# A change to a kernel

A Trainium2 kernel in Tile for eight cores. Each change is traced through the code before it is run; then its result is given, and at the end why.

## The inputs

From the reference program:

~~~python
kernel_name = 'mk_perceiver_d1_seqx_r4_b5b664'
~~~

The reference program's inputs, by name, type and shape, before any split over the cores:

~~~text
x: bfloat16 [64, 64, 256]
ctx_768: bfloat16 [64, 256, 192]
L0_xattn_Wq: bfloat16 [256, 512]
L0_xattn_Wk: bfloat16 [192, 512]
L0_xattn_Wv: bfloat16 [192, 512]
L0_xattn_Wo: bfloat16 [512, 256]
L0_xattn_bo: bfloat16 [256]
L0_attn_Wq: bfloat16 [256, 256]
L0_attn_bq: bfloat16 [256]
L0_attn_Wk: bfloat16 [256, 256]
L0_attn_bk: bfloat16 [256]
L0_attn_Wv: bfloat16 [256, 256]
L0_attn_bv: bfloat16 [256]
L0_attn_Wo: bfloat16 [256, 256]
L0_attn_bo: bfloat16 [256]
L0_attn_rw: bfloat16 [16, 16, 64]
L0_ffn_router_w: bfloat16 [256, 8]
L0_ffn_w_in: bfloat16 [8, 256, 256]
L0_ffn_b_in: bfloat16 [8, 256]
L0_ffn_w_out: bfloat16 [8, 256, 256]
L0_ffn_b_out: bfloat16 [8, 256]
~~~

## The kernel

This version passes the check below. Lines that stand in the diff are not repeated here, as marked.

~~~python
import concourse.bass as bass
import concourse.tile as tile
from concourse import libnrt, mybir
F32 = mybir.dt.float32
BF16 = mybir.dt.bfloat16
ALU = mybir.AluOpType
ACTF = mybir.ActivationFunctionType
# ... lines 8 to 14 stand in the diff
    return {"x": (_CORES, None, None), "ctx_768": (_CORES, None, None)}
def kernel(tc, ins, outs):
    nc = tc.nc
    out = outs[0]
    V, S, G, P, D = nc.vector, nc.scalar, nc.gpsimd, nc.tensor, nc.sync
    with (
        tc.sbuf_pool(name="const", bufs=1) as cst,
        tc.sbuf_pool(name="work", bufs=2) as wk,
# ... lines 23 to 64 stand in the diff
        D.dma_start(out=bin_b[:], in_=ins["L0_ffn_b_in"][:, :].rearrange("e (m p) -> p e m", p=128), allow_slow_non_contiguous=True)
        bout = cst.tile([8, 256], BF16, name="bout")
# ... lines 67 to 298 stand in the diff
                                 qp[:, pr % 4, pr // 4, tt * 128 + bb * 64 : tt * 128 + bb * 64 + 64], kvbd[t][:, bb, pr, :],
                                 start=True, stop=True)
                nv = n_ps[:, 0:272].rearrange("p (h e) -> p h e", h=16)
                rn = wk.tile([128, 16], F32, tag="rn", name="rn")
                V.tensor_scalar(out=rn[:], in0=nv[:, :, 16], scalar1=1e-6, scalar2=None, op0=ALU.add)
# ... lines 304 to 370 stand in the diff
            for arm in tc.SwitchCoreId([ET.Pool, ET.SP], n=128):
                rank = arm.logical % 8
                root = libnrt.PhysicalAddress.from_phys(
                    libnrt.logical_to_physical_core_id(arm.logical - rank, 0))
                if rank:
                    mask = libnrt.get_dma_mask_from_physical(arm.pa.phys, root.phys)
                    for t in range(NT):
                        cc.remote_dma(gath[:, t, rank - 1, :], osb[t][:], remote_sem=cc.sems[t],
                                      pid=root.pnc, routing_id=root.rid, dma_engine_mask=mask)
                else:
                    cc.wait_entry_barrier(synchronizes=[gath[:]])
                    for t in range(NT):
                        n = 0
                        for r in range(1, 8):
                            src = libnrt.logical_to_physical_core_id(arm.logical + r, 0)
                            n += libnrt.get_dma_mask_from_physical(src, root.phys).bit_count()
                        cc.wait_inc(cc.sems[t], n, acquire=[gath[:, t]])
                        D.dma_start(out=outv[t][:, 0, :], in_=osb[t][:])
                        D.dma_start(out=outv[t][:, 1:8, :], in_=gath[:, t])
~~~

## The check

Each version is built for the chip and then run in the instruction-level simulator with its race detector on. The run must end, and the outputs must be finite and agree with the reference within bounds. A version can fail by a data race, a semaphore race, a deadlock, NaN or inf, wrong values, a read of memory that it has not written, or a refusal by the build. The simulator fills memory that was never written with NaN and refuses most reads of bytes that still belong to an earlier tile. Tile gives a tile its slot at its first write; tiles of one tag take their slots in the order in which the code first writes them, while other ready work may be reordered; a deadlock over slots is found when the kernel is built. The race detector takes semaphore waits and drains, with what follows from them, as order. Queue order serves between TensorE's matmuls and transposes, except in the row-tile case below; on another engine it does not order a compute instruction's write after an earlier compute instruction's read, whatever the distance. It also counts as data races, when nothing orders them, two engines on one PSUM bank and 32-partition quadrant, reads included; two matmuls from different row tiles of one tiling mode into one bank and quadrant; and two Pool instructions in which different Q7 cores both read or both write the same 16 partitions, the cores being counted from each operand's start partition. A wait on an engine's compute instruction covers its earlier compute instructions. Most reads of SBUF or PSUM bytes last written under another tensor's name are refused, padding included.

## Change 1, to the kernel above

~~~diff
--- before.py
+++ after.py
@@ -8,7 +8,6 @@
 AX = mybir.AxisListType
 ET = mybir.EngineType
 _CORES = ("core_a", "core_b", "hbm")
-NB = 8
 NT = 4
 BIG = -3.0e38
 def input_shard_spec():
@@ -23,42 +22,45 @@
         tc.sbuf_pool(name="keep", bufs=1) as kp_,
         tc.psum_pool(name="ps", bufs=2) as ps,
     ):
+        ctx = cst.tile([128, 8, 2, 192], BF16, name="ctx")
+        ctxv = ins["ctx_768"][:, :, :].rearrange("b (p u) c -> p b u c", u=2)
         x_sb = cst.tile([128, NT, 256], BF16, name="x_sb")
-        D.dma_start(out=x_sb[:], in_=ins["x"][:, :, :].rearrange("(t b) i d -> (b i) t d", t=NT))
+        xv = ins["x"][:, :, :].rearrange("(t b) i d -> (b i) t d", t=NT)
         wk_sb = cst.tile([128, 2, 512], BF16, name="wk_sb")
-        D.dma_start(out=wk_sb[:, 0, :], in_=ins["L0_xattn_Wk"][0:128, :])
-        D.dma_start(out=wk_sb[:, 1, :], in_=ins["L0_xattn_Wk"][64:192, :])
+        wv_sb = cst.tile([128, 2, 512], BF16, name="wv_sb")
         wq_sb = cst.tile([128, 2, 512], BF16, name="wq_sb")
+        D.dma_start(out=ctx[:, 0:2], in_=ctxv[:, 0:2])
+        S.dma_start(out=x_sb[:, 0:2], in_=xv[:, 0:2])
+        for ab in range(2):
+            D.dma_start(out=wk_sb[:, ab, :], in_=ins["L0_xattn_Wk"][64 * ab : 64 * ab + 128, :])
         S.dma_start(out=wq_sb[:], in_=ins["L0_xattn_Wq"][:, :].rearrange("(k p) e -> p k e", p=128))
-        ctx = cst.tile([128, 16, 194], BF16, name="ctx")
-        ctxv = ins["ctx_768"][:, :, :].rearrange("b (u p) c -> p (b u) c", p=128)
-        for i in range(4):
-            eng = S if i % 2 else D
-            eng.dma_start(out=ctx[:, 4 * i : 4 * i + 4, 0:192], in_=ctxv[:, 4 * i : 4 * i + 4, :])
-        wvl = cst.tile([128, 8, 65], BF16, name="wvl")
-        wvh = cst.tile([65, 8, 65], BF16, name="wvh")
-        G.memset(wvl[:, :, 64:65], 0.0)
-        G.memset(wvh[:], 0.0)
-        G.memset(wvh[64:65, :, 64:65], 1.0)
-        G.memset(ctx[:, :, 192:194], 1.0)
-        wv = ins["L0_xattn_Wv"]
-        D.dma_start(out=wvl[:, :, 0:64], in_=wv[0:128, :].rearrange("c (h d) -> c h d", h=8))
-        D.dma_start(out=wvh[0:64, :, 0:64], in_=wv[128:192, :].rearrange("c (h d) -> c h d", h=8))
+        for ab in range(2):
+            S.dma_start(out=wv_sb[:, ab, :], in_=ins["L0_xattn_Wv"][64 * ab : 64 * ab + 128, :])
+        D.dma_start(out=ctx[:, 2:4], in_=ctxv[:, 2:4])
+        D.dma_start(out=x_sb[:, 2:4], in_=xv[:, 2:4])
+        D.dma_start(out=ctx[:, 4:8], in_=ctxv[:, 4:8])
         wo_sb = cst.tile([128, 4, 256], BF16, name="wo_sb")
         D.dma_start(out=wo_sb[:], in_=ins["L0_xattn_Wo"][:, :].rearrange("(k p) e -> p k e", p=128))
         bc = {}
-        for nm in ("L0_xattn_bo", "L0_attn_bo", "L0_attn_bv"):
+        def bcast(nm):
             bc[nm] = cst.tile([128, 256], BF16, name="bc_" + nm)
             D.dma_start(out=bc[nm][:], in_=ins[nm][:].unsqueeze(0).to_broadcast([128, 256]))
         lw = {}
-        for nm in ("Wq", "Wk", "Wv", "Wo"):
+        def load_lw(nm):
             lw[nm] = cst.tile([128, 2, 256], BF16, name="l" + nm)
             D.dma_start(out=lw[nm][:], in_=ins["L0_attn_" + nm][:, :].rearrange("(k p) e -> p k e", p=128))
+        bcast("L0_xattn_bo")
+        rw_sb = cst.tile([128, 2, 64], BF16, name="rw_sb")
+        D.dma_start(out=rw_sb[:], in_=ins["L0_attn_rw"][:, :, :].rearrange("(m h) d f -> (h d) m f", m=2))
         lb = cst.tile([128, 2, 2], BF16, name="lb")
         for i, nm in enumerate(("bq", "bk")):
             D.dma_start(out=lb[:, i, :], in_=ins["L0_attn_" + nm][:].rearrange("(m p) -> p m", p=128), allow_slow_non_contiguous=True)
-        rw_sb = cst.tile([128, 2, 64], BF16, name="rw_sb")
-        D.dma_start(out=rw_sb[:], in_=ins["L0_attn_rw"][:, :, :].rearrange("(m h) d f -> (h d) m f", m=2))
+        load_lw("Wq")
+        load_lw("Wk")
+        load_lw("Wv")
+        bcast("L0_attn_bv")
+        load_lw("Wo")
+        bcast("L0_attn_bo")
         rt_sb = cst.tile([128, 2, 8], BF16, name="rt_sb")
         D.dma_start(out=rt_sb[:], in_=ins["L0_ffn_router_w"][:, :].rearrange("(k p) e -> p k e", p=128))
         bin_b = cst.tile([128, 8, 2], BF16, name="bin_b")
@@ -67,232 +69,224 @@
         D.dma_start(out=bout[:], in_=ins["L0_ffn_b_out"][:, :])
         win = cst.tile([128, 8, 2, 256], BF16, name="win")
         wout = cst.tile([128, 8, 2, 256], BF16, name="wout")
-        for i in range(4):
-            D.dma_start(out=win[:, 2 * i : 2 * i + 2], in_=ins["L0_ffn_w_in"][2 * i : 2 * i + 2, :, :].rearrange("e (k p) h -> p e k h", p=128))
-        for i in range(4):
-            D.dma_start(out=wout[:, 2 * i : 2 * i + 2], in_=ins["L0_ffn_w_out"][2 * i : 2 * i + 2, :, :].rearrange("e (k p) h -> p e k h", p=128))
+        for i in range(2):
+            D.dma_start(out=win[:, 4 * i : 4 * i + 4], in_=ins["L0_ffn_w_in"][4 * i : 4 * i + 4, :, :].rearrange("e (k p) h -> p e k h", p=128))
+            D.dma_start(out=wout[:, 4 * i : 4 * i + 4], in_=ins["L0_ffn_w_out"][4 * i : 4 * i + 4, :, :].rearrange("e (k p) h -> p e k h", p=128))
         ident = cst.tile([128, 128], BF16, name="ident")
-        G.memset(ident[:], 0.0)
+        V.memset(ident[:], 0.0)
         G.affine_select(out=ident[:], in_=ident[:], compare_op=ALU.not_equal, fill=1.0, base=0,
                         pattern=[[-1, 128]], channel_multiplier=1)
         mhalf = cst.tile([128, NT], F32, name="mhalf")
-        G.memset(mhalf[:], -0.5)
-        sel = cst.tile([8, 8, 128], BF16, name="sel")
-        G.memset(sel[:], 0.0)
-        G.affine_select(out=sel[:], in_=sel[:], compare_op=ALU.not_equal, fill=1.0, base=0,
-                        pattern=[[-1, 8], [0, 128]], channel_multiplier=1)
-        par = cst.tile([128, 2], F32, name="par")
-        idv = ident[:].rearrange("p (a two d) -> p two a d", two=2, d=16)
-        for hh in range(2):
-            V.tensor_reduce(out=par[:, hh : hh + 1], in_=idv[:, hh], axis=AX.XY, op=ALU.add)
-        rwbd = cst.tile([128, 2, 128], BF16, name="rwbd")
-        for hh in range(2):
-            V.tensor_scalar(out=rwbd[:, :, hh * 64 : hh * 64 + 64], in0=rw_sb[:], scalar1=par[:, hh : hh + 1],
-                            scalar2=None, op0=ALU.mult)
-        lbf = cst.tile([128, 2, 2], F32, name="lbf")
-        G.tensor_copy(lbf[:], lb[:])
-        binf = cst.tile([128, 8, 2], F32, name="binf")
-        G.tensor_copy(binf[:], bin_b[:])
+        V.memset(mhalf[:], -0.5)
+        v_sb = cst.tile([128, 16, 8, 65], BF16, name="v_sb")
+        V.memset(v_sb[:, :, :, 64:65], 1.0)
         vext, kvbd = [], []
         for t in range(NT):
             v_ = cst.tile([128, 16, 17], BF16, name=f"vext{t}")
-            G.memset(v_[:, :, 16:17], 1.0)
+            V.memset(v_[:, :, 16:17], 1.0)
             vext.append(v_)
             k_ = cst.tile([128, 2, 8, 34], BF16, name=f"kvbd{t}")
-            G.memset(k_[:], 0.0)
+            V.memset(k_[:], 0.0)
             kvbd.append(k_)
         m8 = []
         for t in range(NT):
             a = cst.tile([128, 8], F32, name=f"m8_{t}")
-            G.memset(a[:, 2:8], BIG)
+            V.memset(a[:, 2:8], BIG)
             b = cst.tile([128, 14], F32, name=f"lgx{t}")
-            G.memset(b[:, 8:14], BIG)
+            V.memset(b[:, 8:14], BIG)
             m8.append((a, b))
-        xb = kp_.tile([128, NT, 256], F32, name="xb")
-        for t in range(NT):
-            G.tensor_tensor(out=xb[:, t, :], in0=x_sb[:, t, :], in1=bc["L0_xattn_bo"][:], op=ALU.add)
-        def layernorm(dst, src, t):
-            st = wk.tile([128, 6], F32, tag="st", name="st", bufs=4)
-            mv = wk.tile([128, 2], F32, tag="mv", name="mv", bufs=4)
-            rs = wk.tile([128, 1], F32, tag="rs", name="rs", bufs=4)
-            V.bn_stats(out=st[:], in_=src)
-            V.bn_aggr(out=mv[:], in_=st[:])
-            V.tensor_scalar(out=rs[:], in0=mv[:, 1:2], scalar1=1e-5, scalar2=None, op0=ALU.add)
-            G.tensor_tensor(out=rs[:], in0=rs[:], in1=mhalf[:, 0:1], op=ALU.pow)
-            V.tensor_scalar(out=dst, in0=src, scalar1=mv[:, 0:1], scalar2=rs[:], op0=ALU.subtract, op1=ALU.mult)
-        def one(name="m", dt=F32, cols=512, parts=128):
-            return ps.tile([128, cols], dt, tag="one", name=name, bufs=4)
-        def big(name="b"):
-            return ps.tile([128, 2, 512], F32, tag="big", name=name, bufs=2)
-        def transposes(dst, pieces, evac):
-            tp = one("tp", BF16, 1024)
-            for i, a in enumerate(pieces):
-                P.transpose(tp[:, i * 128 : i * 128 + 128], a, ident[:])
-            evac(dst, tp[:, 0 : 128 * len(pieces)])
-        ctxT = cst.tile([128, 2, 2048], BF16, name="ctxT")
-        wkT = cst.tile([128, 4, 2, 128], BF16, name="wkT")
-        wkh = cst.tile([128, 4, 128], BF16, name="wkh")
-        G.memset(wkh[:], 0.0)
-        for ab in range(2):
-            tp = one("tpw", BF16, 1024)
-            for pr in range(4):
-                P.transpose(tp[:, pr * 128 : pr * 128 + 128], wk_sb[:, ab, pr * 128 : pr * 128 + 128], ident[:])
-            tv = tp[:, 0:512].rearrange("p (r c) -> p r c", r=4)
-            S.copy(wkT[:, :, ab, :], tv)
-        G.tensor_copy(wkh[0:64, :, 64:128], wkT[0:64, :, 1, 64:128])
-        G.tensor_copy(wkh[64:128, :, 0:64], wkT[64:128, :, 0, 0:64])
-        xnT = kp_.tile([128, 2, 512], BF16, name="xnT")
-        for t in range(NT):
-            xn = wk.tile([128, 256], BF16, tag="xn", name="xn")
-            layernorm(xn[:], x_sb[:, t, :], t)
-            tp = one("tpx", BF16, 1024)
+        sel = cst.tile([8, 8, 128], BF16, name="sel")
+        V.memset(sel[:], 0.0)
+        def late_constants():
+            G.affine_select(out=sel[:], in_=sel[:], compare_op=ALU.not_equal, fill=1.0, base=0,
+                            pattern=[[-1, 8], [0, 128]], channel_multiplier=1)
+            idv = ident[:].rearrange("p (a two d) -> p two a d", two=2, d=16)
+            par = cst.tile([128, 2], F32, name="par")
+            for hh in range(2):
+                V.tensor_reduce(out=par[:, hh : hh + 1], in_=idv[:, hh], axis=AX.XY, op=ALU.add)
+                V.tensor_scalar(out=rwbd[:, :, hh * 64 : hh * 64 + 64], in0=rw_sb[:], scalar1=par[:, hh : hh + 1],
+                                scalar2=None, op0=ALU.mult)
+            G.tensor_copy(lbf[:], lb[:])
+            G.tensor_copy(binf[:], bin_b[:])
+        rwbd = cst.tile([128, 2, 128], BF16, name="rwbd")
+        lbf = cst.tile([128, 2, 2], F32, name="lbf")
+        binf = cst.tile([128, 8, 2], F32, name="binf")
+        def bank(name, dt=F32, tag="m"):
+            return ps.tile([128, 512 if dt is F32 else 1024], dt, tag=tag, name=name, bufs=7 if tag == "m" else 1)
+        def layernorm(src, n):
+            mv = wk.tile([128, n, 2], F32, tag=f"mv{n}", name="mv", bufs=4)
+            rs = wk.tile([128, n], F32, tag=f"rs{n}", name="rs", bufs=4)
+            for i, s in enumerate(src):
+                st = wk.tile([128, 6], F32, tag="st", name="st", bufs=4)
+                V.bn_stats(out=st[:], in_=s)
+                V.bn_aggr(out=mv[:, i, :], in_=st[:])
+            V.tensor_scalar(out=rs[:], in0=mv[:, :, 1], scalar1=1e-5, scalar2=None, op0=ALU.add)
+            G.tensor_tensor(out=rs[:], in0=rs[:], in1=mhalf[:, 0:n], op=ALU.pow)
+            res = []
+            for i, s in enumerate(src):
+                xn = wk.tile([128, 256], BF16, tag="xn", name="xn", bufs=4)
+                V.tensor_scalar(out=xn[:], in0=s, scalar1=mv[:, i, 0:1], scalar2=rs[:, i : i + 1], op0=ALU.subtract, op1=ALU.mult)
+                res.append(xn)
+            return res
+        def turn(dst, xn, copy):
+            tp = bank("tpx", BF16)
             for k in range(2):
                 P.transpose(tp[:, k * 128 : k * 128 + 128], xn[:, k * 128 : k * 128 + 128], ident[:])
-            V.tensor_copy(xnT[:, :, t * 128 : t * 128 + 128], tp[:, 0:256].rearrange("p (k c) -> p k c", k=2))
-        for i in range(4):
+            copy(dst, tp[:, 0:256].rearrange("p (k c) -> p k c", k=2))
+        ctxT = cst.tile([128, NT, 2, 512], BF16, name="ctxT")
+        kT = cst.tile([128, NT, 4, 512], BF16, name="kT")
+        def context(t):
+            tp = bank("tpc", BF16)
             for ab in range(2):
-                tp = one("tpc", BF16, 1024)
                 for u in range(4):
-                    P.transpose(tp[:, u * 128 : u * 128 + 128], ctx[:, 4 * i + u, ab * 64 : ab * 64 + 128], ident[:])
-                V.tensor_copy(ctxT[:, ab, i * 512 : i * 512 + 512], tp[:, 0:512])
+                    P.transpose(tp[:, ab * 512 + u * 128 : ab * 512 + u * 128 + 128],
+                                ctx[:, 2 * t + u // 2, u % 2, ab * 64 : ab * 64 + 128], ident[:])
+            V.tensor_copy(ctxT[:, t].rearrange("p a j -> p (a j)"), tp[:])
+            A, B = ctxT[:, t, 0, :], ctxT[:, t, 1, :]
+            for g in range(2):
+                pe_, po_ = bank("k_ps"), bank("k_ps")
+                ce, co = slice(256 * g, 256 * g + 128), slice(256 * g + 128, 256 * g + 256)
+                P.matmul(pe_[:], wk_sb[:, 0, ce], A, start=True, stop=False)
+                P.matmul(po_[:], wk_sb[:, 1, co], B, start=True, stop=False)
+                P.matmul(pe_[:], wk_sb[64:128, 1, ce], B[64:128], start=False, stop=True)
+                P.matmul(po_[:], wk_sb[0:64, 0, co], A[0:64], start=False, stop=True)
+                S.copy(kT[:, t, 2 * g, :], pe_[:])
+                S.copy(kT[:, t, 2 * g + 1, :], po_[:])
+            for g in range(2):
+                pe_, po_ = bank("v_ps"), bank("v_ps")
+                je, jo = slice(256 * g, 256 * g + 128), slice(256 * g + 128, 256 * g + 256)
+                P.matmul(pe_[:], A[:, je], wv_sb[:, 0, :], start=True, stop=False)
+                P.matmul(po_[:], B[:, jo], wv_sb[:, 1, :], start=True, stop=False)
+                P.matmul(pe_[:], B[64:128, je], wv_sb[64:128, 1, :], start=False, stop=True)
+                P.matmul(po_[:], A[0:64, jo], wv_sb[0:64, 0, :], start=False, stop=True)
+                V.tensor_copy(v_sb[:, 4 * t + 2 * g, :, 0:64], pe_[:].rearrange("p (h d) -> p h d", h=8))
+                V.tensor_copy(v_sb[:, 4 * t + 2 * g + 1, :, 0:64], po_[:].rearrange("p (h d) -> p h d", h=8))
+        xnT = kp_.tile([128, 2, 512], BF16, name="xnT")
         qT = kp_.tile([128, 4, 512], BF16, name="qT")
-        qA = kp_.tile([128, 2, 4, 512], BF16, name="qA")
-        qH = kp_.tile([128, 4, 512], BF16, name="qH")
-        for pr in range(4):
-            q_ps = one("q")
-            for k in range(2):
-                P.matmul(q_ps[:], wq_sb[:, k, pr * 128 : pr * 128 + 128], xnT[:, k, :], start=(k == 0), stop=(k == 1))
-            S.copy(qT[:, pr, :], q_ps[:])
-            for hh in range(2):
-                r = slice(hh * 64, hh * 64 + 64)
-                l_ps = one("ql")
-                P.matmul(l_ps[:], wkT[r, pr, hh, :], qT[r, pr, :], start=True, stop=True)
-                (V.tensor_copy if hh else S.copy)(qA[:, hh, pr, :], l_ps[:])
-            h_ps = one("qh")
-            P.matmul(h_ps[:], wkh[:, pr, :], qT[:, pr, :], start=True, stop=True)
-            V.tensor_copy(qH[:, pr, :], h_ps[:])
+        xb = kp_.tile([128, NT, 256], F32, name="xb")
+        def queries(hf):
+            hs = slice(256 * hf, 256 * hf + 256)
+            xns = layernorm([x_sb[:, 2 * hf + i, :] for i in range(2)], 2)
+            for i in range(2):
+                c = hf * 256 + i * 128
+                turn(xnT[:, :, c : c + 128], xns[i], V.tensor_copy)
+            for g in range(2):
+                q_ps = bank("q")
+                for pr in range(2):
+                    for k in range(2):
+                        e0 = (2 * g + pr) * 128
+                        P.matmul(q_ps[:, pr * 256 : pr * 256 + 256], wq_sb[:, k, e0 : e0 + 128], xnT[:, k, hs], start=(k == 0), stop=(k == 1))
+                S.copy(qT[:, 2 * g : 2 * g + 2, hs], q_ps[:].rearrange("p (r c) -> p r c", r=2))
+        def residual(hf):
+            for i in range(2):
+                t = 2 * hf + i
+                G.tensor_tensor(out=xb[:, t, :], in0=x_sb[:, t, :], in1=bc["L0_xattn_bo"][:], op=ALU.add)
         x1 = kp_.tile([128, NT, 256], F32, name="x1")
         x1b = kp_.tile([128, NT, 256], F32, name="x1b")
         xn2T = kp_.tile([128, 2, 512], BF16, name="xn2T")
         den_all = kp_.tile([128, NT, 8], F32, name="den_all")
-        for t in range(NT):
-            ulo = wk.tile([128, 2, 2, 4, 64], BF16, tag="ulo", name="ulo")
-            ulo = wk.tile([128, 8, 128], BF16, tag="ulo", name="ulo")
-            uhi = wk.tile([65, 8, 128], BF16, tag="uhi", name="uhi")
+        def xattn(t):
+            p = []
             for bb in range(2):
-                b = 2 * t + bb
-                s_ps = big("s")
-                tok = slice(b * 64, b * 64 + 64)
+                tok = slice(t * 128 + bb * 64, t * 128 + bb * 64 + 64)
+                sp = [bank("s_ps"), bank("s_ps")]
+                p_sb = wk.tile([128, 2, 2, 4, 64], BF16, tag="p", name="p_sb", bufs=4)
+                for u in range(2):
+                    j0 = bb * 256 + u * 128
+                    for pr in range(4):
+                        for hh in range(2):
+                            r = slice(hh * 64, hh * 64 + 64)
+                            c0 = (u * 4 + pr) * 64
+                            P.matmul(sp[hh][:, c0 : c0 + 64], kT[r, t, pr, j0 : j0 + 128], qT[r, pr, tok],
+                                     start=True, stop=True, skip_group_check=True)
                 for hh in range(2):
-                    for jt in range(2):
-                        j0 = b * 256 + jt * 128
-                        P.matmul(s_ps[:, hh, jt * 256 : jt * 256 + 256], ctxT[:, hh, j0 : j0 + 128], qA[:, hh, :, tok],
-                                 start=(jt == 0), stop=False, skip_group_check=True)
-                for jt in range(2):
-                    j0 = b * 256 + jt * 128
-                    for hh in range(2):
-                        r = slice(64, 128) if hh == 0 else slice(0, 64)
-                        P.matmul(s_ps[:, hh, jt * 256 : jt * 256 + 256], ctxT[r, 1 - hh, j0 : j0 + 128], qH[r, :, tok],
-                                 start=False, stop=(jt == 1), skip_group_check=True)
-                p_sb = wk.tile([128, 2, 4, 2, 64], BF16, tag="p", name="p_sb", bufs=3)
-                S.activation(p_sb[:].rearrange("p j r h i -> p h j r i"),
-                             s_ps[:].rearrange("p h (j r i) -> p h j r i", j=2, r=4), ACTF.Exp, scale=0.125)
-                lo_ps = one("ulo_ps")
-                hi_ps = one("uhi_ps")
-                for jt in range(2):
-                    rhs = p_sb[:, jt].rearrange("p r h i -> p (r h i)")
-                    P.matmul(lo_ps[:], ctx[:, 2 * b + jt, 0:128], rhs, start=(jt == 0), stop=(jt == 1))
-                for jt in range(2):
-                    rhs = p_sb[:, jt].rearrange("p r h i -> p (r h i)")
-                    P.matmul(hi_ps[0:65, :], ctx[:, 2 * b + jt, 128:193], rhs, start=(jt == 0), stop=(jt == 1))
-                dsl = slice(bb * 64, bb * 64 + 64)
-                V.tensor_copy(ulo[:, :, dsl], lo_ps[:].rearrange("p (h i) -> p h i", h=8))
-                V.tensor_copy(uhi[:, :, dsl], hi_ps[0:65, :].rearrange("p (h i) -> p h i", h=8))
+                    S.activation(p_sb[:, hh].rearrange("p u r i -> p (u r i)"), sp[hh][:], ACTF.Exp, scale=0.125)
+                p.append(p_sb)
             o_sb = wk.tile([128, 8, 64], BF16, tag="o", name="o_sb")
             rden = wk.tile([128, 8], F32, tag="rden", name="rden")
             for g in range(2):
-                o_ps = one("o_ps")
+                o_ps = bank("o_ps")
                 ov = o_ps[:, 0:260].rearrange("p (h e) -> p h e", h=4)
                 for h4 in range(4):
                     h = 4 * g + h4
-                    P.matmul(ov[:, h4, :], ulo[:, h, :], wvl[:, h, :], start=True, stop=False)
-                    P.matmul(ov[:, h4, :], uhi[:, h, :], wvh[:, h, :], start=False, stop=True)
-                V.reciprocal(rden[:, 4 * g : 4 * g + 4], ov[:, :, 64])
+                    for u in range(2):
+                        for bb in range(2):
+                            P.matmul(ov[bb * 64 : bb * 64 + 64, h4, :], p[bb][:, h % 2, u, h // 2, :],
+                                     v_sb[:, 4 * t + 2 * bb + u, h, :], start=(u == 0), stop=(u == 1), skip_group_check=True)
+                V.tensor_copy(den_all[:, t, 4 * g : 4 * g + 4], ov[:, :, 64])
+                V.reciprocal(rden[:, 4 * g : 4 * g + 4], den_all[:, t, 4 * g : 4 * g + 4])
                 V.tensor_tensor(out=o_sb[:, 4 * g : 4 * g + 4, :], in0=ov[:, :, 0:64],
                                 in1=rden[:, 4 * g : 4 * g + 4].unsqueeze(2).to_broadcast([128, 4, 64]), op=ALU.mult)
-            tp = one("tpo", BF16, 1024)
+            tp = bank("tpo", BF16)
             oT = wk.tile([128, 4, 128], BF16, tag="oT", name="oT")
             for k in range(4):
                 P.transpose(tp[:, k * 128 : k * 128 + 128], o_sb[:, 2 * k : 2 * k + 2, :].rearrange("p h d -> p (h d)"), ident[:])
-            S.copy(oT[:].rearrange("p k c -> p (k c)"), tp[:, 0:512])
-            y_ps = one("y_ps")
+            V.tensor_copy(oT[:].rearrange("p k c -> p (k c)"), tp[:, 0:512])
+            y_ps = bank("y_ps")
             for k in range(4):
                 P.matmul(y_ps[:, 0:256], oT[:, k, :], wo_sb[:, k, :], start=(k == 0), stop=(k == 3))
             V.tensor_tensor(out=x1[:, t, :], in0=xb[:, t, :], in1=y_ps[:, 0:256], op=ALU.add)
             G.tensor_tensor(out=x1b[:, t, :], in0=x1[:, t, :], in1=bc["L0_attn_bo"][:], op=ALU.add)
-            xn = wk.tile([128, 256], BF16, tag="xn", name="xn2")
-            layernorm(xn[:], x1[:, t, :], t)
-            tp = one("tpx2", BF16, 1024)
-            for k in range(2):
-                P.transpose(tp[:, k * 128 : k * 128 + 128], xn[:, k * 128 : k * 128 + 128], ident[:])
-            V.tensor_copy(xn2T[:, :, t * 128 : t * 128 + 128], tp[:, 0:256].rearrange("p (k c) -> p k c", k=2))
+            (xn,) = layernorm([x1[:, t, :]], 1)
+            turn(xn2T[:, :, t * 128 : t * 128 + 128], xn, S.copy)
         x2 = kp_.tile([128, NT, 256], F32, name="x2")
         xn3T = kp_.tile([128, 2, 512], BF16, name="xn3T")
         gT = kp_.tile([8, 512], BF16, name="gT")
-        for hf in range(2):
+        def linear(hf):
             hs = slice(hf * 256, hf * 256 + 256)
             qk = []
-            for i, nm in enumerate(("Wq", "Wk")):
-                a_ps = one("a_ps")
+            for i, nm in enumerate(("Wk", "Wq")):
+                a_ps = bank("a_ps")
                 a_sb = wk.tile([128, 2, 256], BF16, tag="a" + nm, name="a_sb")
                 for m in range(2):
                     for k in range(2):
                         P.matmul(a_ps[:, m * 256 : m * 256 + 256], lw[nm][:, k, m * 128 : m * 128 + 128], xn2T[:, k, hs],
                                  start=(k == 0), stop=(k == 1))
-                    S.activation(a_sb[:, m, :], a_ps[:, m * 256 : m * 256 + 256], ACTF.Identity, bias=lbf[:, i, m : m + 1])
+                    S.activation(a_sb[:, m, :], a_ps[:, m * 256 : m * 256 + 256], ACTF.Identity, bias=lbf[:, 1 - i, m : m + 1])
                 qk.append(a_sb)
-            q2, k2 = qk
+            k2, q2 = qk
+            kp = wk.tile([128, 4, 2, 2, 128], BF16, tag="kp", name="kp")
+            qp = wk.tile([128, 4, 2, 256], BF16, tag="qp", name="qp")
+            kb = [bank("kb") for _ in range(4)]
+            for tt in range(2):
+                for m in range(2):
+                    for r in range(4):
+                        rs = slice(32 * r, 32 * r + 32)
+                        c0 = (tt * 2 + m) * 128
+                        P.matmul(kb[r][:, c0 : c0 + 128], k2[rs, m, tt * 128 : tt * 128 + 128], rwbd[rs, m, :],
+                                 start=True, stop=True, tile_position=(32 * r, 0))
+            for r in range(4):
+                V.tensor_scalar(out=kp[:, r].rearrange("p t m f -> p (t m f)"), in0=kb[r][:], scalar1=0.0, scalar2=1e-6,
+                                op0=ALU.max, op1=ALU.add)
             for tt in range(2):
                 t = 2 * hf + tt
-                v_ps = one("v_ps")
+                v_ps = bank("v_ps")
                 for k in range(2):
                     P.matmul(v_ps[:, 0:256], xn2T[:, k, t * 128 : t * 128 + 128], lw["Wv"][:, k, :], start=(k == 0), stop=(k == 1))
                 V.tensor_tensor(out=vext[t][:, :, 0:16], in0=v_ps[:, 0:256].rearrange("p (h d) -> p h d", h=16),
                                 in1=bc["L0_attn_bv"][:].rearrange("p (h d) -> p h d", h=16), op=ALU.add)
-            qp = wk.tile([128, 4, 2, 256], BF16, tag="qp", name="qp")
-            kp = wk.tile([128, 4, 2, 2, 128], BF16, tag="kp", name="kp")
-            kb = [big("kb0"), big("kb1")]
-            for tt in range(2):
-                for m in range(2):
-                    for r in range(4):
-                        rs = slice(32 * r, 32 * r + 32)
-                        c0 = (tt * 2 + m) * 128
-                        P.matmul(kb[r // 2][:, r % 2, c0 : c0 + 128], k2[rs, m, tt * 128 : tt * 128 + 128], rwbd[rs, m, :],
-                                 start=True, stop=True, tile_position=(32 * r, 0))
-            for i in range(2):
-                V.tensor_scalar(out=kp[:, 2 * i : 2 * i + 2].rearrange("p r t m f -> p r (t m f)"), in0=kb[i][:], scalar1=0.0, scalar2=1e-6,
-                                op0=ALU.max, op1=ALU.add)
-            qb = [big("qb0"), big("qb1")]
+            qb = [bank("qb") for _ in range(4)]
             for m in range(2):
                 for r in range(4):
                     rs = slice(32 * r, 32 * r + 32)
-                    P.matmul(qb[r // 2][:, r % 2, m * 256 : m * 256 + 256], rwbd[rs, m, :], q2[rs, m, :],
+                    P.matmul(qb[r][:, m * 256 : m * 256 + 256], rwbd[rs, m, :], q2[rs, m, :],
                              start=True, stop=True, tile_position=(32 * r, 0))
-            for i in range(2):
-                V.tensor_scalar(out=qp[:, 2 * i : 2 * i + 2].rearrange("p r m f -> p r (m f)"), in0=qb[i][:], scalar1=0.0, scalar2=1e-6,
+            for r in range(4):
+                V.tensor_scalar(out=qp[:, r].rearrange("p m f -> p (m f)"), in0=qb[r][:], scalar1=0.0, scalar2=1e-6,
                                 op0=ALU.max, op1=ALU.add)
             for tt in range(2):
                 t = 2 * hf + tt
-                kv_ps = big("kv_ps")
+                kv_ps = [bank("kv_ps"), bank("kv_ps")]
                 for pr in range(8):
                     for bb in range(2):
                         r = slice(bb * 64, bb * 64 + 64)
-                        P.matmul(kv_ps[:, bb, pr * 34 : pr * 34 + 34], kp[r, pr % 4, tt, pr // 4, :],
+                        P.matmul(kv_ps[bb][:, pr * 34 : pr * 34 + 34], kp[r, pr % 4, tt, pr // 4, :],
                                  vext[t][r, 2 * pr : 2 * pr + 2, :].rearrange("p h d -> p (h d)"), start=True, stop=True)
-                kvv = kv_ps[:, :, 0:272].rearrange("p b (r e) -> p b r e", r=8)
-                S.copy(kvbd[t][0:64, :, :, 0:17], kvv[0:64, :, :, 0:17])
-                V.tensor_copy(kvbd[t][64:128, :, :, 17:34], kvv[64:128, :, :, 17:34])
-                n_ps = one("n_ps")
+                for bb in range(2):
+                    kvv = kv_ps[bb][:, 0:272].rearrange("p (r e) -> p r e", r=8)
+                    S.copy(kvbd[t][0:64, bb, :, 0:17], kvv[0:64, :, 0:17])
+                    S.copy(kvbd[t][64:128, bb, :, 17:34], kvv[64:128, :, 17:34])
+                n_ps = bank("n_ps")
                 for pr in range(8):
                     for bb in range(2):
                         P.matmul(n_ps[bb * 64 : bb * 64 + 64, pr * 34 : pr * 34 + 34],
@@ -304,67 +298,96 @@
                 V.reciprocal(rn[:], rn[:])
                 o2 = wk.tile([128, 16, 16], BF16, tag="o2", name="o2")
                 V.tensor_tensor(out=o2[:], in0=nv[:, :, 0:16], in1=rn[:].unsqueeze(2).to_broadcast([128, 16, 16]), op=ALU.mult)
-                tp = one("tpo2", BF16, 1024)
                 o2T = wk.tile([128, 2, 128], BF16, tag="o2T", name="o2T")
-                for k in range(2):
-                    P.transpose(tp[:, k * 128 : k * 128 + 128], o2[:, 8 * k : 8 * k + 8, :].rearrange("p h d -> p (h d)"), ident[:])
-                S.copy(o2T[:].rearrange("p k c -> p (k c)"), tp[:, 0:256])
-                y_ps = one("y2_ps")
+                turn(o2T[:], o2[:].rearrange("p h d -> p (h d)"), S.copy)
+                y_ps = bank("y2_ps")
                 for k in range(2):
                     P.matmul(y_ps[:, 0:256], o2T[:, k, :], lw["Wo"][:, k, :], start=(k == 0), stop=(k == 1))
                 V.tensor_tensor(out=x2[:, t, :], in0=x1b[:, t, :], in1=y_ps[:, 0:256], op=ALU.add)
-                xn = wk.tile([128, 256], BF16, tag="xn", name="xn3")
-                layernorm(xn[:], x2[:, t, :], t)
-                tp = one("tpx3", BF16, 1024)
+                (xn,) = layernorm([x2[:, t, :]], 1)
+                turn(xn3T[:, :, t * 128 : t * 128 + 128], xn, S.copy)
+        def router(hf):
+            lg_ps = bank("lg_ps")
+            mx = wk.tile([128, 2, 8], F32, tag="mx", name="mx")
+            rep = wk.tile([128, 2, 14], F32, tag="rep", name="rep")
+            z = wk.tile([128, 2, 8], F32, tag="z", name="z")
+            th = wk.tile([128, 2, 8], F32, tag="th", name="th")
+            pe = wk.tile([128, 2, 8], F32, tag="pe", name="pe")
+            sm = wk.tile([128, 2], F32, tag="sm", name="sm")
+            gb = wk.tile([128, 2, 8], BF16, tag="gb", name="gb")
+            for tt in range(2):
+                t = 2 * hf + tt
+                tsl = slice(t * 128, t * 128 + 128)
                 for k in range(2):
-                    P.transpose(tp[:, k * 128 : k * 128 + 128], xn[:, k * 128 : k * 128 + 128], ident[:])
-                tsl = slice(t * 128, t * 128 + 128)
-                V.tensor_copy(xn3T[:, :, tsl], tp[:, 0:256].rearrange("p (k c) -> p k c", k=2))
-                lg_ps = one("lg_ps")
-                for k in range(2):
-                    P.matmul(lg_ps[:, 0:8], xn3T[:, k, tsl], rt_sb[:, k, :], start=(k == 0), stop=(k == 1))
+                    P.matmul(lg_ps[:, tt * 8 : tt * 8 + 8], xn3T[:, k, tsl], rt_sb[:, k, :], start=(k == 0), stop=(k == 1))
                 top, lgx = m8[t]
-                V.tensor_copy(lgx[:, 0:8], lg_ps[:, 0:8])
-                mx = wk.tile([128, 8], F32, tag="mx", name="mx")
-                V.max(out=mx[:], in_=lgx[:, 0:8])
-                V.tensor_copy(top[:, 0:2], mx[:, 0:2])
-                rep = wk.tile([128, 14], F32, tag="rep", name="rep")
-                V.match_replace(out=rep[:], in_to_replace=top[:], in_values=lgx[:], imm_value=BIG)
-                nm = wk.tile([128, 1], F32, tag="nm", name="nm")
-                V.tensor_scalar(out=nm[:], in0=mx[:, 0:1], scalar1=-1.0, scalar2=None, op0=ALU.mult)
-                pe = wk.tile([128, 8], F32, tag="pe", name="pe")
-                sm = wk.tile([128, 1], F32, tag="sm", name="sm")
-                S.activation(pe[:], lgx[:, 0:8], ACTF.Exp, bias=nm[:], accum_out=sm[:])
-                V.reciprocal(sm[:], sm[:])
-                gt = wk.tile([128, 8], F32, tag="gt", name="gt")
-                V.scalar_tensor_tensor(out=gt[:], in0=rep[:, 0:8], scalar=BIG, in1=pe[:], op0=ALU.is_equal, op1=ALU.mult)
-                gb = wk.tile([128, 8], BF16, tag="gb", name="gb")
-                V.tensor_scalar(out=gb[:], in0=gt[:], scalar1=sm[:], scalar2=None, op0=ALU.mult)
-                tg = one("tg", BF16, 1024)
-                P.transpose(tg[0:8, 0:128], gb[:], ident[:])
-                V.tensor_copy(gT[:, tsl], tg[0:8, 0:128])
-        hg = kp_.tile([128, 8, 2, 512], BF16, name="hg")
-        for e in range(8):
-            h_ps = big("h_ps")
-            h_sb = wk.tile([128, 2, 512], BF16, tag="h", name="h_sb", bufs=3)
-            for m in range(2):
-                for k in range(2):
-                    P.matmul(h_ps[:, m, :], win[:, e, k, m * 128 : m * 128 + 128], xn3T[:, k, :], start=(k == 0), stop=(k == 1))
-                S.activation(h_sb[:, m, :], h_ps[:, m, :], ACTF.Gelu_apprx_tanh, bias=binf[:, e, m : m + 1])
-            g_ps = one("g_ps")
-            P.matmul(g_ps[:], sel[:, e, :], gT[:], start=True, stop=True)
-            V.tensor_tensor(out=hg[:, e], in0=h_sb[:], in1=g_ps[:].unsqueeze(1).to_broadcast([128, 2, 512]), op=ALU.mult)
-        osb = []
-        for t in range(NT):
-            tsl = slice(t * 128, t * 128 + 128)
-            y_ps = one("ye_ps")
-            P.matmul(y_ps[:, 0:256], gT[:, tsl], bout[:], start=True, stop=False)
+                V.tensor_copy(lgx[:, 0:8], lg_ps[:, tt * 8 : tt * 8 + 8])
+                V.max(out=mx[:, tt, :], in_=lgx[:, 0:8])
+                V.tensor_scalar(out=z[:, tt, :], in0=lgx[:, 0:8], scalar1=mx[:, tt, 0:1], scalar2=None, op0=ALU.subtract)
+                V.tensor_copy(top[:, 0:2], mx[:, tt, 0:2])
+                V.match_replace(out=rep[:, tt, :], in_to_replace=top[:], in_values=lgx[:], imm_value=BIG)
+            S.activation(th[:], z[:], ACTF.Tanh, scale=0.5)
+            V.tensor_scalar(out=z[:], in0=th[:], scalar1=-1.0, scalar2=1.0, op0=ALU.mult, op1=ALU.add)
+            V.reciprocal(z[:], z[:])
+            V.scalar_tensor_tensor(out=pe[:], in0=th[:], scalar=1.0, in1=z[:], op0=ALU.add, op1=ALU.mult)
+            V.tensor_reduce(out=sm[:], in_=pe[:], axis=AX.X, op=ALU.add)
+            V.reciprocal(sm[:], sm[:])
+            V.scalar_tensor_tensor(out=pe[:], in0=rep[:, :, 0:8], scalar=BIG, in1=pe[:], op0=ALU.is_equal, op1=ALU.mult)
+            V.tensor_tensor(out=gb[:], in0=pe[:], in1=sm[:].unsqueeze(2).to_broadcast([128, 2, 8]), op=ALU.mult)
+            tg = bank("tg", BF16)
+            for tt in range(2):
+                P.transpose(tg[0:8, tt * 128 : tt * 128 + 128], gb[:, tt, :], ident[:])
+            V.tensor_copy(gT[:, hf * 256 : hf * 256 + 256], tg[0:8, 0:256])
+        osb = [kp_.tile([128, 256], BF16, name=f"osb{t}") for t in range(NT)]
+        def experts(hf):
+            hs = slice(hf * 256, hf * 256 + 256)
+            y_ps = bank("ye_ps", tag="y")
+            for tt in range(2):
+                P.matmul(y_ps[:, tt * 256 : tt * 256 + 256], gT[:, hf * 256 + tt * 128 : hf * 256 + tt * 128 + 128], bout[:],
+                         start=(tt == 0), stop=False, skip_group_check=True)
+            hgs = {}
+            def project(e):
+                for tt in range(2):
+                    for k in range(2):
+                        P.matmul(y_ps[:, tt * 256 : tt * 256 + 256], hgs[e][:, k, tt * 128 : tt * 128 + 128], wout[:, e, k, :],
+                                 start=False, stop=(e == 7 and k == 1), skip_group_check=True)
             for e in range(8):
-                for k in range(2):
-                    P.matmul(y_ps[:, 0:256], hg[:, e, k, tsl], wout[:, e, k, :], start=False, stop=(e == 7 and k == 1))
-            o = kp_.tile([128, 256], BF16, name=f"osb{t}")
-            V.tensor_tensor(out=o[:], in0=x2[:, t, :], in1=y_ps[:, 0:256], op=ALU.add)
-            osb.append(o)
+                h_ps = bank("h_ps")
+                h_sb = wk.tile([128, 2, 256], BF16, tag="h", name="h_sb", bufs=3)
+                for m in range(2):
+                    for k in range(2):
+                        P.matmul(h_ps[:, m * 256 : m * 256 + 256], win[:, e, k, m * 128 : m * 128 + 128], xn3T[:, k, hs], start=(k == 0), stop=(k == 1))
+                    S.activation(h_sb[:, m, :], h_ps[:, m * 256 : m * 256 + 256], ACTF.Gelu_apprx_tanh, bias=binf[:, e, m : m + 1])
+                g_ps = bank("g_ps")
+                P.matmul(g_ps[:, 0:256], sel[:, e, :], gT[:, hs], start=True, stop=True)
+                hg = wk.tile([128, 2, 256], BF16, tag="hg", name="hg", bufs=3)
+                V.tensor_tensor(out=hg[:], in0=h_sb[:], in1=g_ps[:, 0:256].unsqueeze(1).to_broadcast([128, 2, 256]), op=ALU.mult)
+                hgs[e] = hg
+                if e:
+                    project(e - 1)
+            project(7)
+            for tt in range(2):
+                t = 2 * hf + tt
+                V.tensor_tensor(out=osb[t][:], in0=x2[:, t, :], in1=y_ps[:, tt * 256 : tt * 256 + 256], op=ALU.add)
+        queries(0)
+        residual(0)
+        context(0)
+        xattn(0)
+        context(1)
+        xattn(1)
+        late_constants()
+        linear(0)
+        router(0)
+        context(2)
+        queries(1)
+        residual(1)
+        xattn(2)
+        context(3)
+        xattn(3)
+        linear(1)
+        router(1)
+        experts(0)
+        experts(1)
         gath = kp_.tile([128, NT, 7, 256], BF16, name="gath")
         outv = out[:, :, :].rearrange("b i d -> (b i) d").rearrange("(r t p) d -> t p r d", r=8, t=NT)
         with tc.collective(replica_groups=[list(range(8))], shared_outs=[gath[:]], sems=NT) as cc:
~~~

### Trace

1. The hunks in order.
- Head: `NB` goes.
- Loads: `ctx` becomes [128, 8, 2, 192] with position j = 2p+u; `x_sb` and `ctx` load in pieces; `wv_sb` [128, 2, 512] replaces `wvl`/`wvh`; weight loads move into helpers; `win`/`wout` load four experts each.
- Constants: most memsets go from Pool to Vector; `v_sb` gets a ones column; `late_constants` holds `par`, `rwbd`, `lbf`, `binf` and the `sel` select.
- PSUM: one tag "m" with 7 bufs and "y" with 1 replace "one" (4) and "big" (2).
- Helpers: `layernorm` takes a list; `turn` transposes.
- Cross attention: explicit `kT`, `v_sb`, scores per head half, output by 64-column tiles.
- Linear attention: `kb`, `qb`, `kv_ps` become single banks.
- Router: two tiles at a time, exp taken through tanh.
- Experts: per half, accumulating in "y". Then the call order.

2. Names. Is `NB` still read? No printed line uses it, and the tail uses `NT`. `rwbd`, `lbf` and `binf` are assigned before `late_constants()` is called, and that call precedes `linear(0)`. `bc` and `lw` are filled by the helper calls before `residual(0)`. `osb` is a list of four tiles before the collective reads `osb[t][:]`.

3. Context loads. Batch length 256 splits as (p u), u=2, and `ctx[:, 0:2]`, `2:4`, `4:8` cover all eight batches. `wk_sb[:, 0]` holds rows 0..127 and `wk_sb[:, 1]` rows 64..191; `wv_sb` likewise. `x_sb` is covered by 0:2 and 2:4. Every byte that is later read has a writer under its own name.

4. `context(t)`, t=0. The 8 transposes go to `tp` columns ab*512+u*128, the last at 896..1023, so 1024 bf16 fill one 2 KiB bank. The source `ctx[:, 2 * t + u // 2, u % 2, ...]` puts batch bb, half u at columns bb*256+u*128. A holds channels 0..127, B 64..191. `pe_`: `wk_sb[:, 0, ce]` with A, plus rows 64:128 of `wk_sb[.,1]` (channels 128..191) with B[64:128], gives all 192 once. `po_`: `wk_sb[:, 1, co]` with B (64..191) plus rows 0:64 with A (0..63), again all once. For g=1, ce is 256..383, written to `kT[:, t, 2]`, which is pair 2. Correct.

5. Are two row tiles written into one bank here? `pe_` takes a full 128-row matmul and one 64-row matmul at row 64; `po_` a full one and one at row 0. No bank receives both 64-row positions. A full matmul and a 64-row one are not two row tiles of one tiling mode, so the stated race does not apply. Their order is the queue's, and the Trainium skill's TensorE page says matmuls start and complete in program order.

6. V. For g=0, `je` is columns 0..127, so bb=0, u=0, into `v_sb[:, 4t]`; `jo` into 4t+1. For g=1, bb=1, into 4t+2 and 4t+3. The reader uses `4 * t + 2 * bb + u`. It agrees. Column 64 of each head is one from `V.memset(v_sb[:, :, :, 64:65], 1.0)`.

7. `queries(0)`. `q_ps` has two 256-column groups; the second `start` clears bits only after the first group is closed. The pair e0 = (2g+pr)*128 lands in `qT[:, 2g+pr]`. The two-wide layernorm reads `mhalf[:, 0:2]`, which is written in full. `mv[:, i, :]` is written for both i before `mv[:, :, 1]` is read.

8. Scores in `xattn`. Column c0=(u*4+pr)*64 runs 0..448, so 512 columns fill one bank. hh=0 uses rows 0..63 and `sp[0]`, hh=1 rows 64..127 and `sp[1]`; the row tiles have a bank each. The Exp output keeps the order u, r, i in `p_sb[:, hh]`. First read: `p[bb][:, h % 2, u, h // 2, :]`, matching it.

9. `o_ps` accumulation: does one group's `start` wipe another? For h4=0: u=0,bb=0 starts on quadrants 0-1; u=0,bb=1 on quadrants 2-3; u=1 then adds to each. For h4=1 `start` clears bits of the bank, but h4=0 is already complete and data stays. The PSUM page says the zero region is the bank times the written quadrants. With M=64 the halves are disjoint, and all four matmuls use the same 128 rows. 4*65=260 columns fit.

10. Evacuation: `den_all` gets `ov[:, :, 64]`, the reciprocal reads it from SBUF, and the multiply has one PSUM input. Legal. `oT` takes 512 bf16 columns written by four transposes.

11. `linear`. i=0 is "Wk", so the bias is `lbf[:, 1, m]`, which is bk; `k2, q2 = qk` follows the order. `kb[r]` receives only row tile r, columns (tt*2+m)*128, and is evacuated into `kp[:, r]` as t, m, f. `qb[r]` likewise. `kv_ps[bb]` takes only rows bb*64, 8*34=272 columns. Both diagonal copies are on Scalar and keep their partitions; the off-diagonal blocks are zero from the memset.

12. Slots. Seven "m" banks and one "y" make eight. Does any chain want more? `xattn` can hold four score banks, each freed by its Exp; `linear` holds four `kb`, then `v_ps`, then four `qb`, and the `kb` banks free by Vector ops that depend on no later bank. Within a tag first writes follow code order, and no tile's first write depends on a tile first written later. `hg` has three bufs: e=3 needs `project(0)`, coded at e=1. The second "y" needs only the `osb` adds of half 0. No cycle.

13. Router. `lg_ps` columns 0:8, then 8:16; Vector's read of the first and the matmul of the second share a bank, but Tile serializes two engines in one bank of a tensor. exp(z) = (1+tanh(z/2))/(1−tanh(z/2)), z≤0, so the divisor is between 1 and 2. `th`, 1−th, its reciprocal, (th+1) times it: right. At z=0 it is 1, so `sm` is at least 1. The mask compares `rep[:, :, 0:8]` with BIG, as set by the replacement of the top two; `top[:, 2:8]` and `lgx[:, 8:14]` hold BIG. `sm` is fp32 over the innermost axis.

14. Experts: "y" sets `start` only for tt=0. That clears the bits of the whole 2 KiB bank on all quadrants, so tt=1 with `start=False` overwrites, then accumulates. This is the first idiom the PSUM page gives for two groups sharing a bank. Could tt=1 be issued before tt=0? Both write one bank of the same tile, where two TensorE instructions get queue order, so the earlier goes first. `project` e=0..7 hits both column halves; `hgs[e][:, k, tt*128...]` pairs with `wout[:, e, k, :]`. For e=7 the closing flag falls on k=1 for both halves. The half-1 `start` comes after both half-0 adds, by the slot.

15. Pool instructions: every operand of the remaining ones starts at partition 0, and none touches PSUM; the offset copies for `wkh` are gone. Vector and Scalar operands reach only SBUF or one PSUM tensor.

16. Space, roughly: constants about 84 KiB (with `v_sb` 16640 bytes and `kT` 16384), kept tiles about 44 KiB, work about 40 KiB, well below 208 KiB.

17. Weighing. No fault was found. The riskiest new access is the tt=1 opening matmul of "y" with no `start`; `start=(tt == 0)` on the same bank just ahead of it closes it. Next is the 64-column accumulation in `o_ps`, closed by `start=(u == 0)` per half. The forecast is that the version passes.

Verdict before the run: it passes the check (chance of passing: 88 in 100).

### Result

The version passed the check.

## Why change 1 passed

A near version read memory that it had not written, or went out of bounds:

~~~text
concourse.bass_interp.WorkerFailure: Worker process crashed during simulation: 2 (exit code 1), 3 (exit code 1), 4 (exit code 1), 5 (exit code 1), 6 (exit code 1), 7 (exit code 1), 8 (exit code 1)
Worker 2 raised RuntimeError: Attempt to read data for sbuf tensor xb_204 (id: 53) accessed memory that's uninitialized
(The other workers' errors are in this exception's `raised`, and on stderr.)
~~~

From that version to this one:

~~~diff
--- before.py
+++ after.py
@@ -371,7 +371,7 @@
                 V.tensor_tensor(out=osb[t][:], in0=x2[:, t, :], in1=y_ps[:, tt * 256 : tt * 256 + 256], op=ALU.add)
         queries(0)
+        residual(0)
         context(0)
         xattn(0)
-        residual(0)
         context(1)
         xattn(1)
~~~

`xattn(0)` reads `xb` in `V.tensor_tensor(out=x1[:, t, :], in0=xb[:, t, :], in1=y_ps[:, 0:256], op=ALU.add)`. The only writer of `xb` is `residual(hf)`, which fills tiles 2*hf and 2*hf+1. So `residual(0)` must be called before `xattn(0)`, and `residual(1)` before `xattn(2)`. Both calls stand in that order here.

The near version called `residual(0)` after `xattn(0)`. Tile tracks dependencies over the instructions as the code issues them. A read issued before the write gets no read-after-write edge to it; the later write only has to follow the read. The read of `xb[:, 0, :]` therefore met memory that nothing had written, and the message says so: "sbuf tensor xb_204 (id: 53) accessed memory that's uninitialized". The two versions differ only in where that call stands, so the line `residual(0)` ahead of `context(0)` is what prevents the fault.

In the kernel before the change, the loop `G.tensor_tensor(out=xb[:, t, :], ...)` over all NT tiles stood ahead of the attention loop, so no call order could break it. The rule comes from the message together with the code: in Tile, where a core's own instructions fill a buffer, the write of each part must be issued before the read that needs it.

The trace in hindsight. The forecast was right, but no step tested the place that broke in the near version. Step 2 checked call order for `rwbd`, `lbf`, `binf`, `bc` and `lw`, and never asked who writes `xb` before `xattn` reads it.

Step 15 is false in "every operand of the remaining ones starts at partition 0, and none touches PSUM" only if some Pool operand starts elsewhere or lies in PSUM; recounted, none does, so it stands. Step 12's "four score banks" recounts to two `sp` banks for each of two bb, four.

No step's conclusion is false. The build settles the slot doubt of step 12, and the pass settles the bank-sharing doubts of steps 9 and 14 for the simulator; the chip was not run. Step 16's space figures were estimates: the constants recount to about 88 KiB rather than 84, and the total is still well below 208 KiB.

To carry over. When straight-line code is split into helper functions called in a new order, list for each buffer the call that writes it and check that it is issued before the first call that reads it, half by half.
